# A change to a kernel

A Trainium2 kernel in raw Bass. Each change is traced through the code before it is run; then its result is given, and at the end why.

## The inputs

The reference program's inputs, by name, type and shape:

~~~text
x: float32 [50000, 96]
src: int32 [25000]
dst: int32 [25000]
edge_attr_4: float32 [25000, 4]
L0_gnn_W: float32 [2, 96, 384]
L0_gnn_att_src: float32 [2, 4, 96]
L0_gnn_att_dst: float32 [2, 4, 96]
L0_gnn_bias: float32 [2, 96]
L0_gnn_gamma: float32 [2, 96]
L0_gnn_beta: float32 [2, 96]
L1_gnn_W: float32 [96, 96]
L1_gnn_att_src: float32 [4, 24]
L1_gnn_att_dst: float32 [4, 24]
L1_gnn_bias: float32 [96]
L1_gnn_gamma: float32 [96]
L1_gnn_beta: float32 [96]
L2_gnn_W1: float32 [96, 96]
L2_gnn_b1: float32 [96]
L2_gnn_W2: float32 [96, 96]
L2_gnn_b2: float32 [96]
L3_gnn_W_node: float32 [96, 96]
L3_gnn_b_node: float32 [96]
L3_gnn_g_node: float32 [96]
L3_gnn_beta_node: float32 [96]
L3_gnn_W_edge: float32 [4, 96]
L3_gnn_b_edge: float32 [96]
L3_gnn_g_edge: float32 [96]
L3_gnn_beta_edge: float32 [96]
L3_gnn_W_msg: float32 [288, 96]
L3_gnn_b_msg: float32 [96]
L3_gnn_g_msg: float32 [96]
L3_gnn_beta_msg: float32 [96]
~~~

## The kernel

This version passes the check below. Parts that the changes do not touch are left out, as marked.

~~~python
from contextlib import ExitStack
import concourse.bass as bass
from concourse import mybir
F32 = mybir.dt.float32
I32 = mybir.dt.int32
ALU = mybir.AluOpType
ACT = mybir.ActivationFunctionType
AX = mybir.AxisListType
N = 50000
E = 25000
D = 96
H = 4
DH = D // H
P = 125
NT = N // P
ET = E // P
K = 8
HALF = K // 2
NSTEP = NT // K
ESTEP = ET // K
ROW = D + 2 * H
AGG = D + 1
SPARE = 2 * K * P
CLEAR = (N + SPARE) // P // 16
# ... lines 25 to 31 stand in the diff
    class Signal:
        def __init__(self, name):
            self.sem = whole.enter_context(nc.semaphore(name))
            self.base = 0
        def at(self, count):
            return self.base + count
    def signal(name):
        if name not in signals:
            signals[name] = Signal(name)
        return signals[name]
    class Chain:
        def __init__(self, eng, sig, per, step=0):
            self.eng, self.sig, self.per, self.step, self.k = eng, sig, per, step, 0
        def link(self, ins):
            self.k += 1
            ins.then_inc(self.sig.sem, 1)
            self.eng.wait_ge(self.sig.sem, self.sig.at(self.per * self.step + self.k))
        def done(self):
            assert self.k == self.per, (self.k, self.per)
    def steps(eng, n, body):
        peel = 4 - n % 2
        for s in range(peel):
            body(s, s % 2, s // 2, s if s < 2 else None)
        with eng.Fori(0, (n - peel) // 2) as i:
            body(2 * i + peel, peel % 2, i + peel // 2, None)
            body(2 * i + peel + 1, (peel + 1) % 2, i + (peel + 1) // 2, None)
    class Step:
        def __init__(self, i, c, U):
            self.i, self.c, self.U = i, c, U
# ... lines 61 to 66 stand in the diff
            return self.c >= n
    def pipeline(eng, n, stages, U=2):
        deep = max(lag for lag, _ in stages)
        peel = 4 + deep
        while (n - peel) % U:
            peel += 1
        for c in range(peel):
            for lag, emit in stages:
                if c >= lag:
                    emit(Step(None, c - lag, U))
        with eng.Fori(0, (n - peel) // U) as i:
            for u in range(U):
                for lag, emit in stages:
                    emit(Step(i, peel + u - lag, U))
        for c in range(n, n + deep):
            for lag, emit in stages:
                if c - lag < n:
                    emit(Step(None, c - lag, U))
    def dram(name, shape):
        return nc.dram_tensor(name, shape, F32, kind="Internal").ap()
    t_h0 = dram("t_h0", [N, ROW])
    t_x1 = dram("t_x1", [N, ROW])
    t_g = dram("t_g", [N, ROW])
# ... lines 90 to 97 left out
    d_nf = dram("d_nf", [N, AGG])
    t_agg = dram("t_agg", [N + SPARE, AGG])
    def rows(table, step, w=None):
# ... lines 101 to 106 left out
    def sbw(name, shape, dt=F32):
        return whole.enter_context(nc.sbuf_tensor(name, shape, dt))
    ident = sbw("ident", [128, 128])
# ... lines 110 to 115 left out
    same_f = sbw("same_f", [P, ET])
# ... lines 117 to 128 left out
    def prepare():
        with ExitStack() as ctx:
            def sb(name, shape, dt=F32):
                return ctx.enter_context(nc.sbuf_tensor(name, shape, dt))
# ... lines 133 to 135 left out
            last = sb("last", [P, ET])
# ... lines 137 to 143 left out
            turned = ctx.enter_context(nc.psum_tensor("turned", [P, 2, P], F32))
# ... lines 145 to 148 left out
            def _(sp):
                sp.dma_start(src_idx[:, :], A["src"].rearrange("(p t) -> p t", t=ET)).then_inc(s_ld.sem, 16)
                sp.dma_start(dst_idx[:, :], A["dst"].rearrange("(p t) -> p t", t=ET)).then_inc(s_ld.sem, 16)
                sp.wait_ge(s_pool.sem, s_pool.at(1))
                sp.dma_start(next_i[0:P - 1, :],
                             A["dst"].rearrange("(p t) -> p t", t=ET)[1:P, 0:1], allow_slow_non_contiguous=True).then_inc(s_nx.sem, 16)
# ... lines 155 to 206 left out
            def _(pe):
                pe.wait_ge(s_dve.sem, s_dve.at(14))
                pe.wait_ge(s_pool.sem, s_pool.at(3))
                pe.transpose(turned[:, 0, :], rep[:, 0, :], ident[0:P, 0:P])
                pe.transpose(turned[:, 1, :], rep[:, 1, :], ident[0:P, 0:P]).then_inc(s_pe.sem, 1)
# ... lines 212 to 216 left out
    def norm_stats(dve, link, x, bn, tmp, s_var):
        for k in range(K):
            ins = dve.bn_stats(bn[:, k, :], x[:, k, :])
# ... lines 220 to 229 left out
    def bn_coefficients(name, gram, n, gamma, beta, scale, shift, bias=None):
        with ExitStack() as ctx:
# ... lines 232 to 240 left out
            def _(sp):
                for k, v in [(0, gamma), (1, beta)] + ([(10, bias)] if bias is not None else []):
                    sp.dma_start(col[:, k:k + 1], v.rearrange("(d a) -> d a", a=1),
                                 allow_slow_non_contiguous=True).then_inc(s_ld.sem, 16)
            @block.vector
            def _(dve):
# ... lines 247 to 252 left out
                dve.tensor_tensor(col[:, 5:6], col[:, 3:4], col[:, 4:5], ALU.subtract).then_inc(s_var.sem, 1)
# ... lines 254 to 269 left out
            def _(act):
                act.wait_ge(s_var.sem, s_var.at(1))
                nc.scalar.activation(col[:, 5:6], col[:, 5:6], ACT.Sqrt, bias=eps_col[0:D, :]).then_inc(s_dev.sem, 1)
            @block.tensor
            def _(pe):
                pe.wait_ge(s_dve.sem, s_dve.at(n_link - 2))
                pe.transpose(wide[:, 0, :], rep[:, 0, :], ident[0:D, 0:D])
                pe.transpose(wide[:, 1, :], rep[:, 1, :], ident[0:D, 0:D]).then_inc(s_pe.sem, 1)
# ... lines 278 to 282 left out
    def gat_weights(name, wide, W, a_src, a_dst, heads, at_a, at_mean):
        width = W.shape[1]
        dh = width // heads
        with ExitStack() as ctx:
# ... lines 287 to 293 left out
            def _(sp):
                sp.dma_start(w[:, :, :], W.rearrange("c (h d) -> c h d", h=heads)).then_inc(s_ld.sem, 16)
                sp.dma_start(a[:, 0, :, :], a_src.partition_broadcast(D)).then_inc(s_ld.sem, 16)
                sp.dma_start(a[:, 1, :, :], a_dst.partition_broadcast(D)).then_inc(s_ld.sem, 16)
# ... lines 298 to 313 left out
    def node_phase(name, kind, loads, stores, width, weights, gat=None, held=None, bias=None, gamma=None,
# ... lines 315 to 318 left out
        U = 8 if kind == "layer" else 4
        deep = 2 if held is not None else 4
        normed = kind != "gat" and kind != "gcn"
# ... lines 322 to 324 left out
        with ExitStack() as ctx:
            def sb(nm, shape, dt=F32):
                return ctx.enter_context(nc.sbuf_tensor(f"{name}_{nm}", shape, dt))
            ins = [sb(f"in{j}", [P, deep, K, w]) for j, (_, w) in enumerate(loads)]
# ... lines 329 to 353 left out
            pT = ctx.enter_context(nc.psum_tensor(f"{name}_pT", [D, R_pT, 2, 512], F32))
# ... lines 355 to 357 left out
            s_w, s_set, s_front, s_pool = signal("weights"), signal("setup"), signal("front"), signal("pool_ready")
            s_var, s_dev, s_scale = signal("var_ready"), signal("dev_ready"), signal("scale_ready")
            s_var0, s_dev0, s_scale0 = signal("var0_ready"), signal("dev0_ready"), signal("scale0_ready")
            s_norm, s_h, s_tr, s_hT = signal("normed"), signal("h_ready"), signal("turned"), signal("hT_ready")
            s_mm, s_ev, s_ev2 = signal("product_ready"), signal("product_used"), signal("product_used2")
# ... lines 363 to 385 left out
                def _(dve):
                    dve.memset(hT[:, :, :, :], 1.0)
                    if kind == "last":
                        dve.memset(outs[2][:, :, :, :], 1.0)
                        dve.memset(zeros[:, :], 0.0)
                    if kind == "first":
                        dve.memset(blank[:, :, :], 0.0)
                    dve.memset(wide[:, :], 0.0).then_inc(s_set.sem, 1)
# ... lines 394 to 459 left out
            def _(dve):
# ... lines 461 to 464 left out
                def front(t):
# ... lines 466 to 506 left out
                def scale(t):
# ... lines 508 to 548 left out
            def _(act):
# ... lines 550 to 553 left out
                def apply(t, j, x, y, func, ready, done):
                    act.wait_ge(ready.sem, ready.at(t.s + 1))
                    for k in range(K):
                        last = nc.scalar.activation(y[:, k, 0:D], x[:, k, 0:D], func,
                                                    scale=tmp[:, t.c % R_tmp, j, 5, k:k + 1], bias=tmp[:, t.c % R_tmp, j, 6, k:k + 1])
# ... lines 559 to 601 left out
            def _(pe):
                def turn(t):
                    pe.wait_ge(s_h.sem, s_h.at(t.s + 1))
                    if t.after(R_pT):
                        pe.wait_ge(s_hT.sem, s_hT.at(t.s + 1 - R_pT))
                    for k in range(K):
                        last = pe.transpose(pT[:, t.c % R_pT, k // HALF, (k % HALF) * P:(k % HALF + 1) * P],
                                            buf_h(t)[:, k, 0:D], ident[0:P, 0:P])
                    last.then_inc(s_tr.sem, 1)
                def product(t):
# ... lines 612 to 707 left out
    def aggregate_phase(name, held, with_count, gram):
        with ExitStack() as ctx:
# ... lines 710 to 717 left out
            def _(sp):
                def load(t):
# ... lines 720 to 724 left out
                    sp.dma_start(held[:, bass.ds(t.s * K, K), :], rows(d_y, t.s)).then_inc(s_y[t.c % 4].sem, 16)
# ... lines 726 to 728 left out
            def _(dve):
                dve.memset(zeros[:, :], 0.0).then_inc(s_z.sem, 1)
                def add(t):
                    dve.wait_ge(s_y[t.c % 4].sem, s_y[t.c % 4].at(16 * (t.turn(4) + 1)))
                    dve.wait_ge(s_c[t.c % 4].sem, s_c[t.c % 4].at(16 * (t.turn(4) + 1)))
                    if with_count:
                        dve.tensor_copy(count[:, bass.ds(t.s * K, K)], c[:, t.c % 4, :, D]).then_inc(s_dve.sem, 1)
# ... lines 736 to 745 left out
            def _(act):
                def keep(t):
                    act.wait_ge(s_h.sem, s_h.at(t.s + 1))
                    nc.scalar.copy(held[:, bass.ds(t.s * K, K), :], c[:, t.c % 4, :, 0:D]).then_inc(s_cp.sem, 1)
                pipeline(act, NSTEP, [(0, keep)], 4)
                if with_count:
                    act.wait_ge(s_one.sem, s_one.at(1))
                    nc.scalar.activation(dinv[:, :], dinv[:, :], ACT.Sqrt).then_inc(s_root.sem, 1)
            @block.tensor
            def _(pe):
                pe.wait_ge(s_z.sem, s_z.at(1))
                gram_edge(pe, gram, zeros, True)
                def add_up(t):
                    pe.wait_ge(s_h.sem, s_h.at(t.s + 1))
                    gram_step(pe, gram, c[:, t.c % 4]).then_inc(s_st.sem, 1)
                pipeline(pe, NSTEP, [(0, add_up)], 4)
                gram_edge(pe, gram, zeros, False)
# ... lines 763 to 773 left out
    def gather_step(pool, chain, s, parts):
        for idx, ring_idx, _, _, _, _ in parts:
            ins = pool.tensor_copy(ring_idx, idx[:, bass.ds(s * K, K)])
            chain.k += 1
            ins.then_inc(chain.sig.sem, 1)
        pool.wait_ge(chain.sig.sem, chain.sig.at(chain.per * s + chain.k))
        pool.nop(nofuse=True)
        for _, ring_idx, table, ring, w, sig in parts:
# ... lines 782 to 784 left out
    def scatter_step(pool, chain, ring_idx, sums, sig, step):
        chain.link(pool.tensor_copy(ring_idx, out_idx[:, bass.ds(step * K, K)]))
        pool.nop(nofuse=True)
        for k in range(K):
            pool.indirect_dma_start(out=t_agg, out_offset=GATHER(ap=ring_idx[:, k:k + 1], axis=0),
                                    in_=sums[:, k, :], in_offset=None).then_inc(sig.sem, 16)
    def run_sums(dve, chain, s, b, ks, sums, same, msg, s_m):
        for k in ks:
            prev = sums[:, b, k - 1, :] if k else sums[:, 1 - b, K - 1, :]
            ins = dve.scalar_tensor_tensor(sums[:, b, k, :], prev, same[:, b, k:k + 1], msg[:, k, :],
# ... lines 795 to 797 left out
            else:
                ins.then_inc(s_m.sem, 1)
                dve.wait_ge(s_m.sem, s_m.at(s + 1))
# ... lines 801 to 808 left out
            def _(pe):
                pe.matmul(pc[:, :], mask_f[:, :], tail, start=True, stop=True).then_inc(s_pe.sem, 1)
            @block.vector
            def _(dve):
                dve.wait_ge(s_pe.sem, s_pe.at(1))
                dve.tensor_copy(carry[:, :], pc[:, :]).then_inc(s_dve.sem, 1)
                dve.wait_ge(s_g.sem, s_g.at(16))
                dve.wait_ge(s_dve.sem, s_dve.at(1))
                dve.tensor_tensor(row[:, 1, :], row[:, 0, :], carry[:, :], ALU.add).then_inc(s_dve.sem, 1)
            @block.gpsimd
            def _(pool):
                pool.indirect_dma_start(out=row[:, 0, :], out_offset=None, in_=t_agg,
                                        in_offset=GATHER(ap=fix_idx[:, :], axis=0)).then_inc(s_g.sem, 16)
                pool.wait_ge(s_dve.sem, s_dve.at(2))
                pool.nop(nofuse=True)
                pool.indirect_dma_start(out=t_agg, out_offset=GATHER(ap=fix_idx[:, :], axis=0), in_=row[:, 1, :],
                                        in_offset=None).then_inc(s_s.sem, 16)
                pool.wait_ge(s_s.sem, s_s.at(16))
# ... lines 827 to 830 left out
    def softmax(name, e, e_self, alpha, factor):
        with ExitStack() as ctx:
            def sb(nm, shape):
                return ctx.enter_context(nc.sbuf_tensor(f"{name}_{nm}", shape, F32))
# ... lines 835 to 837 left out
            turned = ctx.enter_context(nc.psum_tensor(f"{name}_turned", [P, 2, 512], F32))
            summed = ctx.enter_context(nc.psum_tensor(f"{name}_summed", [P, 2, H], F32))
# ... lines 840 to 843 left out
            def _(dve):
# ... lines 845 to 868 left out
                c.link(dve.tensor_tensor(e_self, e_self, fw[:, :, :], ALU.subtract))
                dve.wait_ge(s_exp.sem, s_exp.at(1))
                c.link(scans(e, same_f, same_b, ALU.mult, ALU.add, 0.0))
                dve.tensor_copy(ends[:, 0, :], fw[:, :, ET - 1])
# ... lines 873 to 875 left out
                c.link(scans(e, same_f, same_b, ALU.mult, ALU.add, carry))
                c.link(dve.tensor_tensor(den[:, :, :], fw[:, :, :], bw[:, :, :], ALU.add))
                c.link(dve.tensor_tensor(den[:, :, :], den[:, :, :], e, ALU.subtract))
                c.link(dve.scalar_tensor_tensor(den[:, :, :], den[:, :, :], 1e-16, e_self, ALU.add, ALU.add))
                c.link(dve.reciprocal(den[:, :, :], den[:, :, :]))
                c.link(dve.scalar_tensor_tensor(alpha, e, factor, den[:, :, :], ALU.mult, ALU.mult))
                c.done()
            @block.scalar
            def _(act):
                act.wait_ge(s_dve.sem, s_dve.at(9))
                nc.scalar.activation(e, e, ACT.Exp)
                nc.scalar.activation(e_self, e_self, ACT.Exp).then_inc(s_exp.sem, 1)
            @block.tensor
            def _(pe):
                pe.wait_ge(s_dve.sem, s_dve.at(3))
                for j in range(2):
                    for h in range(H):
                        last = pe.transpose(turned[:, j, h * P:(h + 1) * P], rep[:, j, h, :], ident[0:P, 0:P])
                last.then_inc(s_pe.sem, 1)
                pe.wait_ge(s_dve.sem, s_dve.at(11))
                pe.matmul(summed[:, 0, :], mask_f[:, :], ends[:, 0, :], start=True, stop=True)
                pe.matmul(summed[:, 1, :], mask_b[:, :], ends[:, 1, :], start=True, stop=True).then_inc(s_pe.sem, 1)
        s_dve.base += n_link
        s_pe.base += 2
        s_exp.base += 1
    def gat_edges(name, table, W):
# ... lines 902 to 908 stand in the diff
                xd = ctx.enter_context(nc.sbuf_tensor(f"{name}_xd", [P, 2, K, ROW], F32))
# ... lines 910 to 915 stand in the diff
                    def body(s, b, q, first):
                        if first is None:
                            pool.wait_ge(s_used.sem, s_used.at(s - 1))
                        gather_step(pool, Chain(pool, s_pool, 2, s), s,
                                    [(src_idx, idx[:, b, 0, :], table, xs[:, b], ROW, s_g[0][b]),
                                     (dst_idx, idx[:, b, 1, :], table, xd[:, b], ROW, s_g[1][b])])
                    steps(pool, ESTEP, body)
                @block.vector
                def _(dve):
                    def body(s, b, q, first):
# ... lines 926 to 938 stand in the diff
            s_pool.base += 2 * ESTEP
            s_used.base += ESTEP
            softmax(name, e[:, :, :], e_self[:, :, :], alpha[:, :, :], 1.0 / H if W is not None else 1.0)
            sums = sbo("sums", [P, 2, K, AGG])
            with ExitStack() as ctx:
                def sb(nm, shape, dt=F32):
# ... lines 945 to 963 stand in the diff
                @block.gpsimd
                def _(pool):
                    def body(s, b, q, first):
                        pool.wait_ge(s_m.sem, s_m.at(s + 1))
                        scatter_step(pool, Chain(pool, s_pool, 1, s), idx[:, b, :], sums[:, b], s_sc[b], s)
                    steps(pool, ESTEP, body)
                    pool.wait_ge(s_sc[0].sem, s_sc[0].at(16 * K * ((ESTEP + 1) // 2)))
# ... lines 971 to 977 stand in the diff
                        c = Chain(dve, s_dve, links, s)
                        at = bass.ds(s * K, K)
                        c.link(dve.tensor_copy(al[:, b, :, :], alpha[:, :, at].rearrange("p h k -> p k h")))
# ... lines 981 to 1045 stand in the diff
            s_dve.base += links * ESTEP
            s_m.base += ESTEP
            s_set.base += 1
# ... lines 1049 to 1058 stand in the diff
            def sb(nm, shape, dt=F32):
                return ctx.enter_context(nc.sbuf_tensor(f"{name}_{nm}", shape, dt))
            sums = sb("sums", [P, 2, K, AGG])
            x = sb("x", [P, 2, K, AGG])
            same = sb("same", [P, 2, K])
            idx = sb("idx", [P, 2, 2, K], I32)
            s_g = [signal(f"gather_a{b}") for b in range(2)]
            s_sc = [signal(f"scatter_{b}") for b in range(2)]
            s_pool, s_dve, s_m, s_set = signal("pool_chain"), signal("dve_chain"), signal("sums_ready"), signal("setup")
            links = 1 + (K - 1)
            with nc.Block() as block:
                @block.gpsimd
                def _(pool):
                    pool.wait_ge(s_set.sem, s_set.at(1))
                    pool.nop(nofuse=True)
                    def body(s, b, q, first):
                        c = Chain(pool, s_pool, 2, s)
                        c.k = 0 if first == 0 else -1
                        gather_step(pool, c, s, [(src_idx, idx[:, b, 0, :], table, x[:, b], D, s_g[b])])
                        if first != 0:
                            pool.wait_ge(s_m.sem, s_m.at(s))
                            scatter_step(pool, c, idx[:, 1 - b, 1, :], sums[:, 1 - b], s_sc[1 - b], s - 1)
                    steps(pool, ESTEP, body)
                    pool.wait_ge(s_m.sem, s_m.at(ESTEP))
                    b = (ESTEP - 1) % 2
                    c = Chain(pool, s_pool, 2, ESTEP)
                    c.k = -1
                    scatter_step(pool, c, idx[:, b, 1, :], sums[:, b], s_sc[b], ESTEP - 1)
                    pool.wait_ge(s_sc[0].sem, s_sc[0].at(16 * K * ((ESTEP + 1) // 2)))
                    pool.wait_ge(s_sc[1].sem, s_sc[1].at(16 * K * (ESTEP // 2)))
                @block.vector
                def _(dve):
# ... lines 1091 to 1093 left out
                    dve.memset(x[:, :, :, :], 1.0).then_inc(s_set.sem, 1)
                    dve.wait_ge(s_set.sem, s_set.at(1))
                    def body(s, b, q, first):
                        c = Chain(dve, s_dve, links, s)
                        c.link(dve.tensor_copy(same[:, b, :], same_f[:, bass.ds(s * K, K)]))
                        dve.wait_ge(s_g[b].sem, s_g[b].at(16 * K * (q + 1)))
                        if first is None:
                            dve.wait_ge(s_sc[b].sem, s_sc[b].at(16 * K * q))
                        run_sums(dve, c, s, b, range(K), sums, same, x[:, b], s_m)
                        c.done()
# ... lines 1104 to 1108 left out
                    def _(sp):
                        mlp.load(sp)
                    @block.scalar
                    def _(act):
                        mlp.features(act)
                    @block.tensor
                    def _(pe):
                        mlp.products(pe)
# ... lines 1117 to 1125 left out
    class EdgeMlp:
        def __init__(self, ctx, name, wmsg):
            def sb(nm, shape, dt=F32):
                return ctx.enter_context(nc.sbuf_tensor(f"{name}_{nm}", shape, dt))
# ... lines 1130 to 1140 left out
            pT = ctx.enter_context(nc.psum_tensor(f"{name}_pT", [4, 2, 512], F32))
            pY = ctx.enter_context(nc.psum_tensor(f"{name}_pY", [D, 2, 512], F32))
            pC = ctx.enter_context(nc.psum_tensor(f"{name}_pC", [AGG, D], F32))
            s_ld, s_now, s_tr, s_hT = signal("mlp_load"), signal("h_ready"), signal("turned"), signal("hT_ready")
            s_mm, s_ev, s_dve, s_dev = signal("product_ready"), signal("product_used"), signal("mlp_chain"), signal("mlp_dev")
            s_pe, s_set, s_acc = signal("mlp_done"), signal("mlp_setup"), signal("squared")
            def load(sp):
                column = lambda v: v.rearrange("(d a) -> d a", a=1)
                sp.dma_start(attr[:, :, :], A["edge_attr_4"].rearrange("(p t) c -> p t c", t=ET)).then_inc(s_ld.sem, 16)
# ... lines 1150 to 1154 left out
                sp.dma_start(bm[D:AGG, :], row1(A["L3_gnn_b_msg"])).then_inc(s_ld.sem, 16)
            def prepare_shift(dve):
                dve.memset(shift[:, :], 0.0).then_inc(s_set.sem, 1)
            def coefficients(dve):
                dve.wait_ge(s_set.sem, s_set.at(1))
# ... lines 1160 to 1175 left out
            def features(act):
                act.wait_ge(s_ld.sem, s_ld.at(16 * 7))
                def step(t):
                    nc.scalar.copy(now[:, t.b], attr[:, bass.ds(t.s * K, K), :]).then_inc(s_now.sem, 1)
                    for h in range(2):
                        act.wait_ge(s_tr.sem, s_tr.at(2 * t.s + h + 1))
                        if t.after(2):
                            act.wait_ge(s_mm.sem, s_mm.at(2 * (t.s - 1)))
                        nc.scalar.copy(aT[:, t.b, h, :], pT[:, h, 0:HALF * P]).then_inc(s_hT.sem, 1)
                    for h in range(2):
                        act.wait_ge(s_mm.sem, s_mm.at(2 * t.s + h + 1))
                        if t.after(1) or h:
                            act.wait_ge(s_acc.sem, s_acc.at(2 * t.s + h))
                        nc.scalar.activation(r[:, h, :], pY[:, h, 0:HALF * P], ACT.Relu, bias=cols[:, 0:1],
                                             accum_out=acc[:, 0, bass.ds(2 * t.s + h, 1)]).then_inc(s_ev.sem, 1)
                        act.wait_ge(s_ev.sem, s_ev.at(2 * t.s + h + 1))
                        nc.scalar.activation(r2[:, :], r[:, h, :], ACT.Square,
                                             accum_out=acc[:, 1, bass.ds(2 * t.s + h, 1)]).then_inc(s_acc.sem, 1)
# ... lines 1194 to 1197 left out
            def products(pe):
                pe.wait_ge(s_ld.sem, s_ld.at(16 * 7))
                def step(t):
                    pe.wait_ge(s_now.sem, s_now.at(t.s + 1))
                    for h in range(2):
                        if t.after(1):
                            pe.wait_ge(s_hT.sem, s_hT.at(2 * t.s))
# ... lines 1205 to 1207 left out
                        last.then_inc(s_tr.sem, 1)
                    for h in range(2):
                        pe.wait_ge(s_hT.sem, s_hT.at(2 * t.s + h + 1))
                        if t.after(1):
                            pe.wait_ge(s_ev.sem, s_ev.at(2 * t.s))
                        pe.matmul(pY[:, h, 0:HALF * P], we[:, :], aT[:, t.b, h, :], start=True,
                                  stop=True).then_inc(s_mm.sem, 1)
# ... lines 1215 to 1228 left out
    def message_edges(name, wmsg, gram):
        with ExitStack() as ctx:
            def sb(nm, shape, dt=F32):
                return ctx.enter_context(nc.sbuf_tensor(f"{name}_{nm}", shape, dt))
# ... lines 1233 to 1241 left out
            msg = sb("msg", [P, 2, K, AGG])
            zeros = sb("zeros", [P, AGG])
            sums = sb("sums", [P, 2, K, AGG])
            same = sb("same", [P, 2, K])
# ... lines 1246 to 1251 left out
            s_sc = [signal(f"scatter_{b}") for b in range(2)]
            s_pool, s_dve, s_m, s_set = signal("pool_chain"), signal("dve_chain"), signal("sums_ready"), signal("setup")
            s_ld, s_now, s_ta, s_aT = signal("load_a0"), signal("h_ready"), signal("turned"), signal("hT_ready")
            s_ea, s_f, s_tx, s_xT = signal("edge_product"), signal("features"), signal("rows_turned"), signal("rows_ready")
            s_mm, s_relu, s_st = signal("product_ready"), signal("normed"), signal("summed")
            links = 1 + (K - 1)
            with nc.Block() as block:
                @block.sync
                def _(sp):
                    sp.dma_start(attr[:, :, :], A["edge_attr_4"].rearrange("(p t) c -> p t c", t=ET))\
                        .then_inc(s_ld.sem, 16)
                    sp.dma_start(we[:, :], A["L3_gnn_W_edge"]).then_inc(s_ld.sem, 16)
                    sp.dma_start(be[:, :], A["L3_gnn_b_edge"].rearrange("(d a) -> d a", a=1),
                                 allow_slow_non_contiguous=True).then_inc(s_ld.sem, 16)
                    for j in range(2):
                        sp.dma_start(w[:, j, :], A["L3_gnn_W_msg"][j * D:(j + 1) * D, :]).then_inc(s_ld.sem, 16)
                @block.gpsimd
                def _(pool):
# ... lines 1270 to 1276 left out
                    def scatter(t):
                        pool.wait_ge(s_m.sem, s_m.at(t.s + 1))
# ... lines 1279 to 1282 left out
                    pool.wait_ge(s_sc[0].sem, s_sc[0].at(16 * K * ((ESTEP + 1) // 2)))
                    pool.wait_ge(s_sc[1].sem, s_sc[1].at(16 * K * (ESTEP // 2)))
                @block.vector
                def _(dve):
# ... lines 1287 to 1289 left out
                    dve.memset(msg[:, :, :, :], 1.0).then_inc(s_set.sem, 1)
                    dve.wait_ge(s_set.sem, s_set.at(1))
                    def rows_back(t):
                        for j in range(2):
                            dve.wait_ge(s_tx.sem, s_tx.at(2 * t.s + j + 1))
                            if t.after(1):
                                dve.wait_ge(s_mm.sem, s_mm.at(t.s))
                            dve.tensor_copy(xT[:, j], pX[:, j, :, 0:HALF * P]).then_inc(s_xT.sem, 1)
                    def run(t):
# ... lines 1299 to 1301 left out
                        if t.after(2):
                            dve.wait_ge(s_sc[t.b].sem, s_sc[t.b].at(16 * K * t.q))
# ... lines 1304 to 1307 left out
                def _(act):
                    act.wait_ge(s_ld.sem, s_ld.at(80))
                    act.wait_ge(s_set.sem, s_set.at(1))
                    def features(t):
                        nc.scalar.copy(now[:, t.b], attr[:, bass.ds(t.s * K, K), :]).then_inc(s_now.sem, 1)
                        for j in range(2):
                            act.wait_ge(s_ta.sem, s_ta.at(2 * t.s + j + 1))
                            nc.scalar.copy(aT[:, j, :], pA[0:4, 0:HALF * P]).then_inc(s_aT.sem, 1)
                            act.wait_ge(s_ea.sem, s_ea.at(2 * t.s + j + 1))
                            if t.after(1):
                                act.wait_ge(s_mm.sem, s_mm.at(t.s))
# ... lines 1319 to 1330 left out
                def _(pe):
# ... lines 1332 to 1346 left out
                    def turn(t):
# ... lines 1348 to 1355 left out
                    def product(t):
# ... lines 1357 to 1385 left out
    def last_sum(name):
        with ExitStack() as ctx:
            def sb(nm, shape, dt=F32):
                return ctx.enter_context(nc.sbuf_tensor(f"{name}_{nm}", shape, dt))
# ... lines 1390 to 1393 left out
            s_dve, s_ev, s_pool = signal("dve_chain"), signal("product_used"), signal("pool_ready")
# ... lines 1395 to 1448 left out
            def _(sp):
                sp.dma_start(out, src).then_inc(s.sem, 16)
                sp.wait_ge(s.sem, s.at(16))
# ... lines 1452 to 1461 left out
    def gram_bank(ctx, name):
        return ctx.enter_context(nc.psum_tensor(name, [D, AGG], F32))[:, :]
# ... lines 1464 to 1535 left out
~~~

## The check

Each version is built for the chip and then run in the instruction-level simulator with its race detector on. The run must end, and the outputs must be finite and agree with the reference within bounds. A version can fail by a data race, a semaphore race, a deadlock, NaN or inf, wrong values, a read of memory that it has not written, or a refusal by the build. The simulator fills memory that was never written with NaN and refuses most reads of bytes that still belong to an earlier tile.

## Change 1, to the kernel above

~~~diff
--- before.py
+++ after.py
@@ -25,7 +25,7 @@
 BIG = 1.0e30
 EPS = 1e-5
 SLOPE = 0.2
-DEBUG = "zz"
+DEBUG = "edges0"
 def build(nc, A, out):
     whole = ExitStack()
     signals = {}
@@ -61,6 +61,9 @@
             self.b = c % 2
             self.s = c if i is None else U * i + c
             self.q = self.turn(2)
+        @property
+        def before(self):
+            return Step(self.i, self.c - 1, self.U)
         def turn(self, R):
             return self.c // R if self.i is None else (self.U // R) * self.i + self.c // R
         def after(self, n):
@@ -902,7 +905,10 @@
         with ExitStack() as outer:
             def sbo(nm, shape, dt=F32):
                 return outer.enter_context(nc.sbuf_tensor(f"{name}_{nm}", shape, dt))
-            z = sbo("z", [P, ET, D])
+            if W is None:
+                z = sbo("z", [P, ET, D])
+            else:
+                zT = sbo("zT", [D, 2 * ESTEP, HALF * P])
             e, e_self, alpha = sbo("e", [P, H, ET]), sbo("es", [P, H, ET]), sbo("alpha", [P, H, ET])
             with ExitStack() as ctx:
                 xs = ctx.enter_context(nc.sbuf_tensor(f"{name}_xs", [P, 2, K, ROW], F32))
@@ -910,6 +916,10 @@
                 idx = ctx.enter_context(nc.sbuf_tensor(f"{name}_idx", [P, 2, 2, K], I32))
                 s_g = [[signal(f"gather_{c}{b}") for b in range(2)] for c in "ab"]
                 s_pool, s_used = signal("pool_chain"), signal("inputs_used")
+                s_tr, s_hT = signal("turned"), signal("hT_ready")
+                if W is not None:
+                    zr = ctx.enter_context(nc.sbuf_tensor(f"{name}_zr", [P, 2, K, D], F32))
+                    pT = ctx.enter_context(nc.psum_tensor(f"{name}_pT", [D, 2, 2, 512], F32))
                 block = ctx.enter_context(nc.Block())
                 @block.gpsimd
                 def _(pool):
@@ -926,13 +936,37 @@
                         for sg in s_g:
                             dve.wait_ge(sg[b].sem, sg[b].at(16 * K * (q + 1)))
                         at = bass.ds(s * K, K)
-                        dve.tensor_tensor(z[:, at, :], xs[:, b, :, 0:D], xd[:, b, :, 0:D], ALU.subtract)
+                        if W is not None and first is None:
+                            dve.wait_ge(s_tr.sem, s_tr.at(s - 1))
+                        dve.tensor_tensor(z[:, at, :] if W is None else zr[:, b], xs[:, b, :, 0:D], xd[:, b, :, 0:D], ALU.subtract)
                         dve.tensor_tensor(e[:, :, at], xs[:, b, :, D:D + H].rearrange("p k h -> p h k"),
                                           xd[:, b, :, D + H:ROW].rearrange("p k h -> p h k"), ALU.add)
                         dve.tensor_tensor(e_self[:, :, at], xd[:, b, :, D:D + H].rearrange("p k h -> p h k"),
                                           xd[:, b, :, D + H:ROW].rearrange("p k h -> p h k"),
                                           ALU.add).then_inc(s_used.sem, 1)
                     steps(dve, ESTEP, body)
+                if W is not None:
+                    @block.tensor
+                    def _(pe):
+                        def turn(t):
+                            pe.wait_ge(s_used.sem, s_used.at(t.s + 1))
+                            if t.after(2):
+                                pe.wait_ge(s_hT.sem, s_hT.at(t.s - 1))
+                            for k in range(K):
+                                last = pe.transpose(pT[:, t.b, k // HALF, (k % HALF) * P:(k % HALF + 1) * P],
+                                                    zr[:, t.b, k, :], ident[0:P, 0:P])
+                            last.then_inc(s_tr.sem, 1)
+                        pipeline(pe, ESTEP, [(0, turn)])
+                    @block.scalar
+                    def _(act):
+                        def keep(t):
+                            act.wait_ge(s_tr.sem, s_tr.at(t.s + 1))
+                            nc.scalar.copy(zT[:, bass.ds(2 * t.s, 2), :],
+                                           pT[:, t.b, :, 0:HALF * P]).then_inc(s_hT.sem, 1)
+                        pipeline(act, ESTEP, [(0, keep)])
+            if W is not None:
+                s_tr.base += ESTEP
+                s_hT.base += ESTEP
             for sg in s_g:
                 sg[0].base += 16 * K * ((ESTEP + 1) // 2)
                 sg[1].base += 16 * K * (ESTEP // 2)
@@ -945,19 +979,17 @@
                     return ctx.enter_context(nc.sbuf_tensor(f"{name}_{nm}", shape, dt))
                 idx = sb("sidx", [P, 2, K], I32)
                 al = sb("al", [P, 2, K, H])
-                msg = sb("msg", [P, K, AGG])
-                same = sb("same", [P, 2, K])
+                msg = sb("msg", [P, 2, K, AGG])
+                same = sb("same", [P, 4, K])
                 s_sc = [signal(f"scatter_{b}") for b in range(2)]
                 s_pool, s_dve, s_m, s_set = signal("pool_chain"), signal("dve_chain"), signal("sums_ready"), signal("setup")
                 s_zc, s_tr, s_hT, s_mm = signal("h_ready"), signal("turned"), signal("hT_ready"), signal("product_ready")
-                s_ev, s_w = signal("product_used"), signal("weights")
+                s_ev, s_w, s_al, s_part = signal("product_used"), signal("weights"), signal("front"), signal("normed")
                 if W is not None:
-                    zc = sb("zc", [P, 2, K, D])
-                    zT = sb("zT", [D, 2, 2, HALF * P])
+                    zc = sb("zc", [D, 2, 2, HALF * P])
                     w = sb("w", [D, H * D])
-                    pT = ctx.enter_context(nc.psum_tensor(f"{name}_pT", [D, 2, 512], F32))
-                    pY = ctx.enter_context(nc.psum_tensor(f"{name}_pY", [P, 4, 512], F32))
-                    links = 2 + (K // 2) * (H - 1) + (K - 1)
+                    pY = ctx.enter_context(nc.psum_tensor(f"{name}_pY", [P, K, 512], F32))
+                    links = 2 * (H - 1) + (K - 1)
                 else:
                     links = 2 + 1 + (K - 1)
                 block = ctx.enter_context(nc.Block())
@@ -971,7 +1003,7 @@
                     pool.wait_ge(s_sc[1].sem, s_sc[1].at(16 * K * (ESTEP // 2)))
                 @block.vector
                 def _(dve):
-                    dve.memset(msg[:, :, :], 1.0)
+                    dve.memset(msg[:, :, :, :], 1.0)
                     dve.memset(sums[:, :, :, :], 0.0).then_inc(s_set.sem, 1)
                     dve.wait_ge(s_set.sem, s_set.at(1))
                     def body(s, b, q, first):
@@ -981,65 +1013,105 @@
                         c.link(dve.tensor_copy(same[:, b, :], same_f[:, at]))
                         if first is None:
                             dve.wait_ge(s_sc[b].sem, s_sc[b].at(16 * K * q))
-                        if W is None:
-                            c.link(dve.tensor_tensor(
-                                msg[:, :, 0:D].rearrange("p k (h c) -> p k h c", h=H),
-                                z[:, at, :].rearrange("p k (h c) -> p k h c", h=H),
-                                al[:, b, :, :].unsqueeze(3).broadcast_to([P, K, H, DH]), ALU.mult))
-                            run_sums(dve, c, s, b, range(K), sums, same, msg, s_m)
+                        c.link(dve.tensor_tensor(
+                            msg[:, b, :, 0:D].rearrange("p k (h c) -> p k h c", h=H),
+                            z[:, at, :].rearrange("p k (h c) -> p k h c", h=H),
+                            al[:, b, :, :].unsqueeze(3).broadcast_to([P, K, H, DH]), ALU.mult))
+                        run_sums(dve, c, s, b, range(K), sums, same, msg[:, b], s_m)
+                        c.done()
+                    def gates(t):
+                        at = bass.ds(t.s * K, K)
+                        dve.tensor_copy(al[:, t.b, :, :], alpha[:, :, at].rearrange("p h k -> p k h"))
+                        dve.tensor_copy(same[:, t.c % 4, :], same_f[:, at]).then_inc(s_al.sem, 1)
+                    def one_sum(c, t, k):
+                        if k == 0:
+                            if t.after(1):
+                                dve.wait_ge(s_m.sem, s_m.at(t.s))
+                            if t.after(2):
+                                dve.wait_ge(s_sc[t.b].sem, s_sc[t.b].at(16 * K * t.q))
                         else:
-                            for j in range(K // 2):
-                                dve.wait_ge(s_mm.sem, s_mm.at((K // 2) * s + j + 1))
-                                for h in range(H):
-                                    for k in (2 * j, 2 * j + 1):
-                                        y, a = pY[:, k % 4, h * D:(h + 1) * D], al[:, b, k, h:h + 1]
-                                        if h == 0:
-                                            ins = dve.tensor_scalar(msg[:, k, 0:D], y, a, None, ALU.mult)
-                                        else:
-                                            ins = dve.scalar_tensor_tensor(msg[:, k, 0:D], y, a, msg[:, k, 0:D],
-                                                                           ALU.mult, ALU.add)
-                                    if h < H - 1:
-                                        c.link(ins)
-                                ins.then_inc(s_ev.sem, 1)
-                                dve.wait_ge(s_ev.sem, s_ev.at((K // 2) * s + j + 1))
-                                run_sums(dve, c, s, b, (2 * j, 2 * j + 1), sums, same, msg, s_m)
-                        c.done()
-                    steps(dve, ESTEP, body)
+                            dve.wait_ge(s_dve.sem, c.before)
+                        prev = sums[:, t.b, k - 1, :] if k else sums[:, 1 - t.b, K - 1, :]
+                        ins = dve.scalar_tensor_tensor(sums[:, t.b, k, :], prev, same[:, t.c % 4, k:k + 1],
+                                                       msg[:, t.b, k, :], ALU.mult, ALU.add)
+                        if k < K - 1:
+                            c.k += 1
+                            ins.then_inc(s_dve.sem, 1)
+                            c.before = s_dve.at(c.per * c.step + c.k)
+                        else:
+                            ins.then_inc(s_m.sem, 1)
+                    def heads(t):
+                        c = Chain(dve, s_dve, links, t.s)
+                        c.k = 0 if t.c == 0 else -(HALF - 1)
+                        dve.wait_ge(s_al.sem, s_al.at(t.s + 1))
+                        for g in range(2):
+                            ago = (t, 0) if g else (t.before, HALF) if t.c else None
+                            c.before = s_dve.at(c.per * c.step + c.k) if t.c or g else None
+                            dve.wait_ge(s_part.sem, s_part.at(2 * t.s + g + 1))
+                            for h in range(1, H):
+                                for k in range(g * HALF, (g + 1) * HALF):
+                                    ins = dve.scalar_tensor_tensor(
+                                        msg[:, t.b, k, 0:D], pY[:, k, h * D:(h + 1) * D], al[:, t.b, k, h:h + 1],
+                                        msg[:, t.b, k, 0:D], ALU.mult, ALU.add)
+                                if h < H - 1:
+                                    c.k += 1
+                                    ins.then_inc(s_dve.sem, 1)
+                                    head = s_dve.at(c.per * c.step + c.k)
+                                    if ago:
+                                        one_sum(c, ago[0], ago[1] + h - 1)
+                                    dve.wait_ge(s_dve.sem, head)
+                                else:
+                                    ins.then_inc(s_ev.sem, 1)
+                            if ago:
+                                one_sum(c, ago[0], ago[1] + 2)
+                                one_sum(c, ago[0], ago[1] + 3)
+                            dve.wait_ge(s_ev.sem, s_ev.at(2 * t.s + g + 1))
+                    if W is None:
+                        steps(dve, ESTEP, body)
+                    else:
+                        pipeline(dve, ESTEP, [(0, gates), (1, heads)], 4)
+                        c = Chain(dve, s_dve, links, ESTEP)
+                        c.k = -(HALF - 1)
+                        c.before = s_dve.at(c.per * c.step + c.k)
+                        for k in range(HALF, K):
+                            one_sum(c, Step(None, ESTEP - 1, 4), k)
+                        dve.wait_ge(s_m.sem, s_m.at(ESTEP))
                 if W is not None:
                     @block.sync
                     def _(sp):
                         sp.dma_start(w[:, :], W).then_inc(s_w.sem, 16)
                     @block.scalar
                     def _(act):
-                        def body(s, b, q, first):
-                            nc.scalar.copy(zc[:, b, :, :], z[:, bass.ds(s * K, K), :]).then_inc(s_zc.sem, 1)
-                            for r in range(2):
-                                act.wait_ge(s_tr.sem, s_tr.at(2 * s + r + 1))
-                                if first is None:
-                                    act.wait_ge(s_mm.sem, s_mm.at((K // 2) * (s - 1)))
-                                nc.scalar.copy(zT[:, b, r, :], pT[:, r, 0:HALF * P]).then_inc(s_hT.sem, 1)
-                        steps(act, ESTEP, body)
+                        act.wait_ge(s_set.sem, s_set.at(1))
+                        def fetch(t):
+                            if t.after(2):
+                                act.wait_ge(s_mm.sem, s_mm.at(2 * (t.s - 1)))
+                            nc.scalar.copy(zc[:, t.b], zT[:, bass.ds(2 * t.s, 2), :]).then_inc(s_zc.sem, 1)
+                        def head0(t):
+                            act.wait_ge(s_al.sem, s_al.at(t.s + 1))
+                            if t.after(2):
+                                act.wait_ge(s_m.sem, s_m.at(t.s - 1))
+                            for g in range(2):
+                                act.wait_ge(s_mm.sem, s_mm.at(2 * t.s + g + 1))
+                                for k in range(g * HALF, (g + 1) * HALF):
+                                    last = nc.scalar.activation(msg[:, t.b, k, 0:D], pY[:, k, 0:D], ACT.Copy,
+                                                                scale=al[:, t.b, k, 0:1])
+                                last.then_inc(s_part.sem, 1)
+                        pipeline(act, ESTEP, [(0, fetch), (1, head0)])
                     @block.tensor
                     def _(pe):
                         pe.wait_ge(s_w.sem, s_w.at(16))
-                        def body(s, b, q, first):
-                            pe.wait_ge(s_zc.sem, s_zc.at(s + 1))
-                            for r in range(2):
-                                pe.wait_ge(s_hT.sem, s_hT.at(2 * s))
-                                for k in range(HALF):
-                                    last = pe.transpose(pT[:, r, k * P:(k + 1) * P], zc[:, b, r * HALF + k, :],
-                                                        ident[0:P, 0:P])
-                                last.then_inc(s_tr.sem, 1)
-                            for j in range(K // 2):
-                                pe.wait_ge(s_hT.sem, s_hT.at(2 * s + j // 2 + 1))
-                                if first != 0 or j > 0:
-                                    pe.wait_ge(s_ev.sem, s_ev.at((K // 2) * s + j - 1))
-                                for k in (2 * j, 2 * j + 1):
-                                    last = pe.matmul(pY[:, k % 4, 0:H * D],
-                                                     zT[:, b, k // HALF, (k % HALF) * P:(k % HALF + 1) * P], w[:, :],
+                        def product(t):
+                            pe.wait_ge(s_zc.sem, s_zc.at(t.s + 1))
+                            for g in range(2):
+                                if t.after(1):
+                                    pe.wait_ge(s_ev.sem, s_ev.at(2 * (t.s - 1) + g + 1))
+                                for k in range(g * HALF, (g + 1) * HALF):
+                                    last = pe.matmul(pY[:, k, 0:H * D],
+                                                     zc[:, t.b, g, (k % HALF) * P:(k % HALF + 1) * P], w[:, :],
                                                      start=True, stop=True)
                                 last.then_inc(s_mm.sem, 1)
-                        steps(pe, ESTEP, body)
+                        pipeline(pe, ESTEP, [(0, product)])
             s_sc[0].base += 16 * K * ((ESTEP + 1) // 2)
             s_sc[1].base += 16 * K * (ESTEP // 2)
             s_pool.base += ESTEP
@@ -1049,10 +1121,10 @@
             if W is not None:
                 s_w.base += 16
                 s_zc.base += ESTEP
-                s_tr.base += 2 * ESTEP
-                s_hT.base += 2 * ESTEP
-                s_mm.base += (K // 2) * ESTEP
-                s_ev.base += (K // 2) * ESTEP
+                s_al.base += ESTEP
+                s_part.base += 2 * ESTEP
+                s_mm.base += 2 * ESTEP
+                s_ev.base += 2 * ESTEP
             close_segments(name + "_close", sums[:, (ESTEP - 1) % 2, K - 1, :])
     def gcn_edges(name, table, mlp=None):
         with ExitStack() as ctx:
~~~

### Trace

1. The hunks, in order.
- `DEBUG` becomes "edges0"; its uses are in left-out lines.
- `Step.before` is added: the same step with `c - 1`.
- First block of `gat_edges`: with `W`, `z` gives way to `zT` [96, 50, 500]. `zr` and `pT` [D,2,2,512] (4 banks) are added, along with PE `turn` and ACT `keep`, using `s_tr` and `s_hT`.
- Second block: `msg` is doubled, `same` gets 4 slots, `zc` becomes [D,2,2,500], `pY` takes 8 banks, `links = 2 * (H - 1) + (K - 1)`, and `s_al` and `s_part` are new.
- DVE: `body` remains for `W is None`; `gates`, `one_sum` and `heads` are new for `W`.
- ACT `fetch`/`head0`, PE `product`, and the bases follow.

2. Constants: ET = 200, ESTEP = 25, HALF = 4, H = 4, K = 8. Does the loop split hold? DVE `pipeline` has U = 4 and deep = 1, so peel = 5, (25-5)%4 = 0, and there are 5 trips. In the loop `gates` has c = 5..8 and `heads` has c = 4..7; s = 4i + c keeps `t.c % 4` and `t.b` equal to s%4 and s%2. The tail runs `heads(24)`. ACT with U = 2 peels 5 for 10 trips; PE raises peel 4 to 5, also 10 trips. `before` at c = 4 gives c = 3 and s = 4i+3, with turn(2) = 2i+1. The split is sound.

3. First block: is `zr` overwritten before PE has read it? For s >= 2 (`first is None`) DVE waits `s_tr.at(s - 1)`: s = 2 needs 1, which is turn(0). PE waits `s_used.at(t.s + 1)`, incremented by the last of the three DVE operations, and the Trainium skill gives the VectorE queue as strict FIFO. For `pT`, turn(2) waits `s_hT.at(1)`, which is keep(0), so PE and ACT stay in different banks. Each transpose group writes 4·125 = 500 of 512 columns, inside one bank. Here the waits cover both rings.

4. Space. `zT` is 50·500·4 = 100000 B against 76800 B for `z`. In the first block `zr` adds 6144 B. In the second, `zc` shrinks from 6144 to 8000 less the removed 8000 of the old `zT`, and `msg` grows by 3104 B. The printed sum of that block is roughly 132 KB, well under 208 KiB; persistent buffers are partly left out. PSUM: `pT` closes with the first `ctx`, so 8 banks of `pY` fit if nothing outside holds a bank, which the left-out caller lines decide.

5. ACT and PE in the second block. `product(t)` group g waits `s_ev.at(2*(t.s-1)+g+1)`, so DVE has finished those four banks. `head0` waits `s_mm.at(2*t.s+g+1)`; DVE waits `s_part` before touching the same banks. `fetch(t)` waits `s_mm.at(2*(t.s-1))`: t = 2 needs 2, both products of step 0, before `zc[:, 0]` is rewritten. `head0(2)` waits `s_m.at(1)`, so `msg[:, 0]` has been summed. ACT waits `s_set`, so the `msg` memset precedes it. The copy with a per-partition `scale` reads PSUM and writes SBUF, legal for ScalarE. Nothing unordered here.

6. The `gates` write: could `al[:, t.b]` still be read? gates(2) is issued after heads(0), which ended on `s_ev.at(2)`, and step 0's head0 precedes `s_part` 2, which DVE waited for. `same` has four slots, so the deferred sums of the previous step are not hit. Closed by `dve.wait_ge(s_ev.sem, ...)`.

7. The chain count: how many increments of `s_dve` does one step make, against `links` = 2·3 + 7 = 13? In `heads`, `for h in range(1, H)` is h = 1, 2, 3, and `if h < H - 1` increments for h = 1 and 2 only: 2 per group, 4 per step. `one_sum` increments for k = 0..6: 7 per step. Total 11, not 13. No `c.done()` is called on this path, so the assertion does not see it.

8. Step 0 by hand, values relative to base. `c.k = 0`.
- g = 0, `ago` None: h = 1 makes 1 and waits 1; h = 2 makes 2 and waits 2; h = 3 raises `s_ev`.
- g = 1, `c.before = 2`, `ago = (t, 0)`: h = 1 makes 3; sum k = 0 makes 4 (no waits for t = 0); wait 3. h = 2 makes 5; sum 1 waits 4 and makes 6; wait 5. h = 3 raises `s_ev`. Sum 2 waits 6 and makes 7; sum 3 waits 7 and makes 8.
The semaphore stands at 8, every wait met.

9. Step 1. `c.k = -(HALF - 1) = -3`, `c.step = 1`, so `c.before = at(13 - 3) = at(10)`, while only 8 increments exist. g = 0, `ago = (step 0, 4)`: `s_part.at(3)` is reached, since product(1) group 0 needs `s_ev` 1 only. The h = 1 operations run and make the semaphore 9; `head = at(11)`. Then `one_sum(c, step 0, 4)` has k = 4, so it executes `dve.wait_ge(s_dve.sem, c.before)`, a wait for 10.

10. Can anything supply the tenth increment? In this block `s_dve` is incremented only by `heads` and `one_sum`, both on DVE, and DVE is stopped at this wait. `gates` raises `s_al`; ACT raises `s_zc` and `s_part`; PE raises `s_mm`; Pool has `s_pool` and the scatters. With 11 per step, the constant would have to be 11 for 11 - 3 = 8 to match. So DVE stays at 9 < 10.

11. The rest stops behind it. `sums[:, 0, 7]` is never formed, so `s_m` stays at its base; Pool waits `s_m.at(1)` for the first scatter. ACT's `head0(2)` also waits `s_m.at(1)`, and PE waits on `s_ev`. No timeout path releases any of them.

12. Weighing. The DVE self-wait is certain on every schedule once `gat_edges` runs with a `W`, and comes in its second step of message work. The waits traced before it leave no race. The left-out uses of `DEBUG` and the full PSUM are unknown but secondary. The forecast is a hang: DVE waits for 10 with 9 delivered.

Verdict before the run: it deadlocks (chance of passing: 3 in 100).

### Result

The version deadlocked.

~~~text
DeadlockException: Deadlock detected!
simulate(): machine quiescent with 50 timeline(s) still parked — deadlock:
  core 0 I-1896: parked on SemWait { wait: SyncWait { sync_type: semaphore, id: 147, ant_name: Some("sums_ready"), wait_mode: sem_ge_imm, wait_value: Some(1), wait_reg: None }, receive_overhead_ns: 35 }
  core 0 I-2126: parked on SemWait { wait: SyncWait { sync_type: semaphore, id: 103, ant_name: Some("dve_chain"), wait_mode: sem_ge_imm, wait_value: Some(202), wait_reg: None }, receive_overhead_ns: 7 }
  core 0 I-2772: parked on SemWait { wait: SyncWait { sync_type: semaphore, id: 147, ant_name: Some("sums_ready"), wait_mode: sem_ge_imm, wait_value: Some(1), wait_reg: None }, receive_overhead_ns: 4 }
[cut]
~~~

## Trying a fix

Steps 7 to 10 found this fault. The parked wait on `dve_chain` for 202 fits `s_dve.at(10)` with a likely base of 192; both `sums_ready` waits for 1 stand behind it. `links` must count 11 increments: `2 * (H - 2) + (K - 1)`.

~~~diff
--- before.py
+++ after.py
@@ -990,5 +990,5 @@
                     w = sb("w", [D, H * D])
                     pY = ctx.enter_context(nc.psum_tensor(f"{name}_pY", [P, K, 512], F32))
-                    links = 2 * (H - 1) + (K - 1)
+                    links = 2 * (H - 2) + (K - 1)
                 else:
                     links = 2 + 1 + (K - 1)
~~~

With 11 per step, step 0 ends at 8 and step 1 starts from 11 - 3 = 8; it ends at 19 = 22 - 3. The tail starts at 272 and makes 275, which equals `links * ESTEP`, so the base also agrees. The risk is a race or wrong value that the hang hid in the deferred sums or in `head0`; the traced waits cover both, so a pass is likely. Chance of passing: 88 in 100.

The patched version gave wrong values.

~~~text
output 0 (50000, 96): relative error 1.001e+00 (under 2e-2 is asked for); farthest at (0, 11): -0.24957510828971863 for 173.92433166503906
~~~

### A second try, on top of the first

The run shows the first fault gone: it no longer hangs and reaches the comparison, so a second fault now shows. The message gives output 0 at (0, 11) as -0.2496 against 173.92 and a relative error of 1.001, so the output bears no relation to the reference. Recounting `zT`, `zc`, `pY`, the four products by `al` and the deferred sums gives the same message sums as the old code. What remains is the first changed line: `DEBUG` went from "zz" to "edges0". Likely a left-out line compares it with a phase name and copies an intermediate table to `out` in place of the final result, as the printed `sp.dma_start(out, src)` suggests. The repair has to name no phase, so that line alone returns to "zz"; the new edge code stays.

~~~diff
--- before.py
+++ after.py
@@ -26,5 +26,5 @@
 EPS = 1e-5
 SLOPE = 0.2
-DEBUG = "edges0"
+DEBUG = "zz"
 def build(nc, A, out):
     whole = ExitStack()
~~~

With "zz", the value of the passing version, every phase should run and the last one should write `out`. The new risk is that later phases now run after the changed `gat_edges`: its bases must agree, and they do at 11 per step, 25 for `s_al` and 50 for `s_part`, `s_mm` and `s_ev`. The use of `DEBUG` rests on left-out lines, and a wrong value in the head products would still show, but a pass is likely. Chance of passing: 86 in 100.

The patched version passed the check.

The run confirms both edits together in the simulator; the patched version was not run on a chip. The patch cures the hang and restores the final output, adding no wait. The `links` edit alone ended with wrong values; the `DEBUG` edit alone was never run. It gives up the change's "edges0" setting, and what that setting did remains a guess at left-out lines.

## Why change 1 failed

The deciding rule for the hang is the code's own arithmetic: `per` must equal the increments of one step, since a later step's waits on `s_dve` are counted from `per * step`. Before the change `c.done()` asserted this. A chip would hang too, since the hang page of the Trainium skill names unsatisfiable semaphore waits as a cause; not run.

The wrong values have another rule: a version checked on its final output must keep `DEBUG` on a value that leaves that output in place. The first version passed with "zz". With only `links` mended and "edges0" kept the values were wrong, and returning to "zz" made the check pass, so that setting brought them about. How it does so stands in left-out lines.

The trace in hindsight. The forecast was right, for the right cause. Steps 7 to 9 decided it, step 10 closes off another supplier, and step 11 accounts for the `sums_ready` waits.

One statement in step 4 is false: "`zc` shrinks from 6144 to 8000". `zc` itself grows, from 6144 to 8000 B, and the net fall of 6144 B comes from dropping the old 8000 B `zT` of that block.

Step 12 calls the uses of `DEBUG` secondary. For the hang they were, but the hang hid a second failure that "edges0" brought. The patched version settles step 4's doubt over the full PSUM and the space, in the simulator and build only.

To carry over. When a loop's chained increments are regrouped and its per-step constant is rewritten, recount the increments of one step from the branches and compare with the constant, above all where `done()` no longer asserts it. A changed debug setting is part of the change: a hang can hide what it does to the output.
